# A change to a kernel

A Trainium2 kernel in raw Bass. Each change is traced through the code before it is run; then its result is given, and at the end why.

## The kernel

This version passes the check below. Parts that the changes do not touch are left out, as marked.

~~~python
from contextlib import ExitStack
import concourse.bass as bass
from concourse import mybir
F32 = mybir.dt.float32
BF16 = mybir.dt.bfloat16
F16 = mybir.dt.float16
I32 = mybir.dt.int32
ALU = mybir.AluOpType
ACT = mybir.ActivationFunctionType
AX_X = mybir.AxisListType.X
PE, DVE = mybir.EngineType.PE, mybir.EngineType.DVE
ds = bass.ds
# ... lines 13 to 17 left out
DW = D + 2
HE = H * DW
NB = -(-N // P)
NPAD = NB * P
TAIL = N - (NB - 1) * P
EC = 125
COLS = E // EC
CU = 8
# ... lines 26 to 34 left out
GS = 2
GROUPS = -(-((E + N + NB * (GS * P - 1)) // (GS * P)) // 16) * 16
# ... lines 37 to 39 left out
CROW = CT + 1
CR = H * CROW
# ... lines 42 to 62 left out
def later(g, n=1):
    return not isinstance(g, int) or g >= n
def reused(j):
    return later(j)
def snapped(eng, value):
    return value if isinstance(value, int) else eng.snap(value)
def pipeline(eng, groups, stages, unroll=2, number=False):
    ahead, behind = max(lead for lead, _ in stages), min(lead for lead, _ in stages)
    def at(turn, s):
        numbers = {}
        for lead, fn in stages:
            q = s + lead
            if isinstance(turn, int) and not 0 <= unroll * turn + q < groups:
                continue
            if not number:
                fn(turn + q // unroll, q % unroll)
                continue
            if q not in numbers:
                numbers[q] = snapped(eng, unroll * turn + q)
            fn(turn + q // unroll, q % unroll, numbers[q])
    first = -(-(unroll - behind) // unroll)
    last = (groups - ahead) // unroll
    for t in range(-ahead, unroll * first):
        at(t // unroll, t % unroll)
    with eng.Fori(first, last) as i:
        for s in range(unroll):
            at(i, s)
    for t in range(unroll * last, groups - behind):
        at(t // unroll, t % unroll)
class Carver:
    def __init__(self, area):
        self.area, self.at = area, 0
    def __call__(self, words, dtype=F32, parts=P):
        assert self.at + words <= self.area.shape[1], (self.at, words, self.area.shape)
        v = self.area[0:parts, self.at:self.at + words]
        self.at += words
        return v if dtype == F32 else v.bitcast(dtype)
class Core:
    def __init__(self, nc, ctx):
# ... lines 102 to 115 left out
        self.valid = sb("valid", [P, NB], F32)
        self.ident = sb("ident", [P, P], F32)
# ... lines 118 to 128 left out
        self.psum = ctx.enter_context(nc.psum_tensor("bank", [P, 8 * 512], F32))
        self.bank = [self.psum[:, i * 512:(i + 1) * 512] for i in range(8)]
        def dram(name, shape, dt):
            return nc.dram_tensor(name, shape, dt, kind="Internal").ap()
        self.rec_d = dram("rec_by_dst", [SLOTS, 2], I32)
        self.lo_edge = dram("lo_edge", [COLS * P], F16)
        self.lo_slot = dram("lo_slot", [SLOTS], BF16)
        self.lo_slot_src = dram("lo_slot_src", [T_SRC * P], BF16)
        self.block_d = dram("block_d", [TILES], I32)
        self.block_s = dram("block_s", [TILES], I32)
        self.xl = dram("xl_table", [NPAD, HE], F32)
        self.kv = dram("kv_table", [NPAD, KV], F32)
        self.gates = dram("gates", [TILES, 4 * P], F32)
        self.rowgates = dram("rowgates", [2, TILES], F32)
        self.passing = []
    def sem(self, name):
        s = self.nc.alloc_semaphore(name)
        self.passing.append(s)
        return s
    def gather_sem(self, name):
        return self.ctx.enter_context(self.nc.semaphore(name))
    def recycle(self):
        with self.nc.Block() as block:
            @block.sync
            def _(sp):
                for s in self.passing:
                    sp.sem_clear(s)
        for s in self.passing:
            self.nc.release_semaphore(s)
        self.passing = []
def constants(k, io, by_src):
    nc = k.nc
    cut = Carver(k.node)
    row_i, part_i, tile_i = cut(P, I32), cut(1, I32), cut(TG, I32)
    fill_d = cut(2 * SLOTROW, I32)
    node_f, long_i = cut(NB), cut(T_SRC, I32)
    made, filled, order, stored = k.sem("c_iota"), k.sem("c_fill"), k.sem("c_order"), k.sem("c_stored")
    with nc.Block() as block:
        @block.gpsimd
        def _(pool):
            nc.gpsimd.iota(row_i, pattern=[[1, P]], base=0, channel_multiplier=0).then_inc(made, 1)
            nc.gpsimd.iota(part_i, pattern=[[1, 1]], base=0, channel_multiplier=1).then_inc(made, 1)
            nc.gpsimd.iota(tile_i, pattern=[[1, TG]], base=0, channel_multiplier=TG).then_inc(made, 1)
            nc.gpsimd.iota(k.node_i[:, :], pattern=[[P, NB]], base=0, channel_multiplier=1).then_inc(made, 1)
            nc.gpsimd.iota(long_i, pattern=[[1, T_SRC]], base=0, channel_multiplier=0).then_inc(made, 1)
        @block.vector
        def _(dve):
            do = Order(dve, order)
            do(nc.vector.memset(fill_d, 0))
            nc.vector.memset(fill_d.rearrange("p (s f) -> p s f", f=2)[:, :, 1:2], PAD_KEY).then_inc(filled, 1)
            dve.wait_ge(made, 5)
            do(nc.vector.tensor_copy(k.iota_f[:, :], row_i))
            do(nc.vector.tensor_copy(k.iota_b[:, :], row_i))
            do(nc.vector.tensor_copy(by_src.iota, long_i[0:EC, :]))
            do(nc.vector.tensor_copy(k.part_f[:, :], part_i))
            do(nc.vector.tensor_copy(k.tile_f[:, :], tile_i))
            do(nc.vector.tensor_copy(node_f, k.node_i[:, :]))
            do(nc.vector.tensor_scalar(k.valid[:, :], node_f, float(N), None, ALU.is_lt))
            do(nc.vector.tensor_scalar(k.ident[:, :], k.iota_f[:, :], k.part_f[:, 0:1], None, ALU.is_equal))
            do(nc.vector.tensor_scalar(k.upper[:, :], k.iota_f[:, :], k.part_f[:, 0:1], None, ALU.is_gt))
            do(nc.vector.tensor_scalar(k.lower[:, :], k.iota_f[:, :], k.part_f[:, 0:1], None, ALU.is_lt))
            do(nc.vector.memset(k.ones[:, :], 1.0))
        @block.sync
        def _(sp):
            sp.wait_ge(filled, 1)
            sp.dma_start(k.rec_d.rearrange("(p s) f -> p (s f)", p=P), fill_d).then_inc(stored, 16)
            sp.wait_ge(stored, 16)
def sort_by_dst(k, io, beside):
    nc = k.nc
    cut = Carver(k.node)
    HALF = CU // 2
    raw = {"src": cut(CU * EC, I32, RROWS), "dst": cut(CU * EC, I32, RROWS)}
    rows = {"src": cut(CU * EC, F32, RROWS), "dst": cut(CU * EC, F32, RROWS)}
    lo_i = cut(CU * EC, I32, RROWS)
    lo_b = cut(CU * P // 2, F16, RROWS)
    key = {"src": cut(COLS, F32, EC), "dst": cut(COLS, F32, EC)}
# ... lines 205 to 212 stand in the diff
    self_rec = far(2 * NB, I32).rearrange("p (b f) -> p b f", f=2)
    blk_f, blk_i = cut(TG), cut(TG, I32)
    junk = cut(NB)
    W = HALF * NB
    oh_lo = [cut(HALF * P // 2, BF16).rearrange("p (u m) -> p u m", u=HALF) for _ in range(2)]
    oh_hi = [cut(W // 2, BF16, EC) for _ in range(2)]
    hi3 = [v.rearrange("p (u m) -> p u m", u=HALF) for v in oh_hi]
    lo_bc = [cut(HALF * P, F16) for _ in range(HALF)]
    oh_loT = [cut(HALF * P // 2, F16) for _ in range(4)]
    coarse, fine = [cut(W // 2, F16) for _ in range(2)], [cut(W // 2, F16) for _ in range(2)]
    earlier = [cut(HALF * P // 2, BF16) for _ in range(2)]
    prod = [cut(W, F32, EC) for _ in range(2)]
    eye, off = cut(P // 2, F16), cut(HALF * P // 2, F16)
    one_row, middle_row = cut(P // 2, F16, 1), cut(W // 2, F16, 1)
    records = Records(k, beside.pay)
    pos_d = records.pos
    def one_hot_rows(out, part, col, width):
        shape = [EC, HALF, width]
        return nc.vector.tensor_tensor(out, k.iota_b[0:EC, 0:width].unsqueeze(1).to_broadcast(shape),
                                       part[:, ds(col, HALF)].unsqueeze(2).to_broadcast(shape), ALU.is_equal)
    loaded, order, lo_ready = k.sem("k_loaded"), k.sem("k_order"), k.sem("k_lo_ready")
    rows_ready, turned, stored, keys_done = k.sem("k_rows"), k.sem("k_turned"), k.sem("k_stored"), k.sem("k_copied")
    with nc.Block() as block:
        @block.sync
        def _(sp):
            for name in ("dst", "src"):
                sp.dma_start(raw[name], io[name].rearrange("(r e) -> r e", r=RROWS)).then_inc(loaded, 16)
            sp.wait_ge(lo_ready, 1)
            sp.dma_start(k.lo_edge.rearrange("(r e) -> r e", r=RROWS), lo_b).then_inc(stored, 16)
            sp.wait_ge(stored, 16)
        @block.vector
        def _(dve):
            do = Order(dve, order)
            dve.wait_ge(loaded, 32)
            nc.vector.tensor_copy(rows["dst"], raw["dst"]).then_inc(rows_ready, 1)
            nc.vector.tensor_copy(rows["src"], raw["src"]).then_inc(rows_ready, 1)
            do(nc.vector.memset(lo_b, float(2 * P)))
            do(nc.vector.tensor_scalar(lo_i, raw["dst"], P - 1, None, ALU.bitwise_and))
            nc.vector.tensor_copy(lo_b.rearrange("p (c e) -> p c e", e=P)[:, :, 0:EC],
                                  lo_i.rearrange("p (c e) -> p c e", e=EC)).then_inc(lo_ready, 1)
            for n, name in enumerate(("dst", "src")):
                for half in range(2):
                    dve.wait_ge(turned, 2 * n + half + 1)
                    dst = key[name].rearrange("p (r g) -> p g r", g=CU)[:, 4 * half:4 * half + 4, :]
                    do(nc.vector.tensor_copy(dst, k.bank[2 * n + half][0:EC, 0:4 * RROWS].rearrange("p (g r) -> p g r", g=4)))
            do(nc.vector.tensor_copy(beside.pay[:, :, 0], key["src"]))
            do(nc.vector.tensor_copy(beside.pay[:, :, 1], key["dst"]))
            do(nc.vector.tensor_copy(key_i, key["dst"]))
            do(nc.vector.tensor_scalar(part_i, key_i, P - 1, None, ALU.bitwise_and))
            do(nc.vector.tensor_copy(lo, part_i))
            do(nc.vector.tensor_scalar(part_i, key_i, 7, None, ALU.logical_shift_right))
            do(nc.vector.tensor_copy(hi, part_i))
            beside.key_blocks(do, key["src"])
        @block.tensor
        def _(pe):
            for n, name in enumerate(("dst", "src")):
                pe.wait_ge(rows_ready, n + 1)
                for half in range(2):
                    for g in range(4):
                        c = (4 * half + g) * EC
                        last = nc.tensor.transpose(k.bank[2 * n + half][0:EC, g * RROWS:(g + 1) * RROWS],
                                                   rows[name][:, c:c + EC], k.ident[0:RROWS, 0:RROWS])
# ... lines 275 to 288 stand in the diff
                    dve.wait_ge(oh_free[s], HU // 2 * i + n // 2 + 1)
                    c = HU * HALF * i + n * HALF
                    one_hot_rows(oh_lo[s][0:EC], lo, c, P)
                    one_hot_rows(hi3[s], hi, c, NB).then_inc(oh_ready[s], 1)
        @block.scalar
        def _(act):
            beside.count(act)
# ... lines 296 to 302 stand in the diff
                for n in range(HU):
# ... lines 304 to 310 stand in the diff
    blk_ready, stored, scattered = k.sem("t_blk"), k.sem("t_stored"), k.gather_sem("t_scat")
    with nc.Block() as block:
# ... lines 313 to 322 stand in the diff
                                       ALU.add))
            do(nc.vector.memset(one_row, 1.0))
            do(nc.vector.memset(middle_row, float(MIDDLE)))
            dve.wait_ge(summed, 1)
            block_tiles(k, do, k.bank[1][:, 0:NB], tot_i, tiles_f, tend, tbase, blk_f, blk_i, junk, GS)
            nc.vector.tensor_copy(blk_i, blk_f).then_inc(blk_ready, 1)
            do(nc.vector.scalar_tensor_tensor(out=start, in0=tbase, scalar=float(P), in1=k.bank[2][:, 0:NB],
                                              op0=ALU.mult, op1=ALU.add))
# ... lines 331 to 340 stand in the diff
        @block.tensor
        def _(pe):
            pe.wait_ge(cnt_ready, 1)
            nc.tensor.matmul(k.bank[1][:, 0:NB], k.ones[:, :], cnt, start=True, stop=True)
            nc.tensor.matmul(k.bank[2][:, 0:NB], k.upper[:, :], cnt, start=True, stop=True).then_inc(summed, 1)
        @block.sync
        def _(sp):
            sp.wait_ge(blk_ready, 1)
            sp.dma_start(k.block_d.rearrange("(p g) -> p g", p=P), blk_i).then_inc(stored, 16)
            sp.wait_ge(stored, 16)
    bc_ready = [k.sem(f"r_bc{s}") for s in range(HALF)]
    names = ("init", "coarse", "fine", "onehotT", "onehot", "flipped", "lo_rows", "matched", "earlier", "updated", "looked",
# ... lines 353 to 359 stand in the diff
    move_on_vector, move_on_scalar, move_on_tensor, move_on_sync = beside.permute()
    norm_on_sync, norm_on_scalar, norm_on_tensor, norm_on_vector, wait_features = norm_parts(
        k, k.feat[:, -2 * COLS - 4 * P:-2 * COLS], k.y2, k.node[:, 0:NPAD], k.node[:, NPAD:2 * NPAD], io["x"], "0")
    table_on_sync, table_on_scalar, table_on_tensor, table_on_vector = table_parts(*layer_tables(k, io, 1))
    sorted_src = k.sem("r_sorted")
    R = CU
    with nc.Block() as block:
        @block.sync
        def _(sp):
            def load_keys(j, s):
                if s % 2:
                    return
                h = R * j + s
                if reused(j):
                    sp.wait_ge(ohT_ready, h - R + 2)
                sp.dma_start(lo_bc[s // 2], k.lo_edge[ds(h * (HALF * P), 2 * HALF * P)].partition_broadcast(P)
                             ).then_inc(bc_ready[s // 2], 16)
            pipeline(sp, halves, [(0, load_keys)], R)
            beside.on_sync(sp)
            move_on_sync(sp)
            sp.sem_inc(sorted_src, 1)
            norm_on_sync(sp)
            table_on_sync(sp)
        @block.scalar
# ... lines 384 to 396 stand in the diff
                if later(h, 2):
                    act.wait_ge(updated, h - 1)
                nc.scalar.copy(oh_lo[s % 2].rearrange("p u m -> p (u m)"), flip[s % 2]).then_inc(lo_set, 1)
            def mark_earlier(j, s):
                h = R * j + s
                act.wait_ge(matched, h + 1)
# ... lines 403 to 409 stand in the diff
            wait_features(act)
# ... lines 411 to 417 stand in the diff
                if later(h, 2):
                    pe.wait_ge(lo_set, h - 1)
                for u in range(HALF):
                    last = nc.tensor.matmul(flip[s % 2][:, u * P:(u + 1) * P], oh_loT[s % 4][:, u * P:(u + 1) * P], eye,
                                            start=True, stop=True)
                last.then_inc(flipped, 1)
            def match_keys(j, s):
                h = R * j + s
                if later(h, 2):
                    pe.wait_ge(earlier_set, h - 1)
                nc.tensor.matmul(match[s % 2], eye, off, start=True, stop=True)
                for u in range(HALF):
                    keys = oh_loT[s % 4][:, u * P:(u + 1) * P]
                    last = nc.tensor.matmul(match[s % 2][:, u * P:(u + 1) * P], keys, keys, start=False, stop=True,
                                            skip_group_check=True)
                last.then_inc(matched, 1)
            def keep_clock(j, s):
                for _ in range(1):
                    nc.tensor.matmul(k.bank[2], eye, off, start=True, stop=True)
            def update(j, s):
                h = R * j + s
                pe.wait_ge(hi_set, h + 1)
# ... lines 440 to 446 stand in the diff
                h = R * j + s
                if later(h, 2):
                    pe.wait_ge(multiplied, h - 1)
                nc.tensor.matmul(look[s % 2], one_row, middle_row, start=True, stop=True)
                for u in range(HALF):
                    for part in (coarse, fine):
                        nc.tensor.matmul(look[s % 2][:, u * NB:(u + 1) * NB], oh_loT[s % 4][:, u * P:(u + 1) * P],
                                         part[s % 2][:, u * NB:(u + 1) * NB], start=False, stop=True, skip_group_check=True)
            def count_earlier(j, s):
                h = R * j + s
                pe.wait_ge(earlier_set, h + 1)
                for u in range(HALF):
                    last = nc.tensor.matmul(look[s % 2][:, u * NB:(u + 1) * NB], earlier[s % 2][0:EC, u * P:(u + 1) * P],
                                            hi3[s % 2][:, u, :], start=False, stop=True, skip_group_check=True)
                last.then_inc(looked, 1)
            pipeline(pe, halves, [(1, flip_keys), (1, match_keys), (0, keep_clock), (0, update), (0, look_up), (0, count_earlier)], R)
            beside.on_tensor(pe)
            move_on_tensor(pe)
            norm_on_tensor(pe)
            table_on_tensor(pe)
        @block.vector
        def _(dve):
            def high_rows(j, s):
                h = R * j + s
                if later(h, 2):
                    dve.wait_ge(looked, h - 1)
                    dve.wait_ge(multiplied, h - 1)
                one_hot_rows(hi3[s % 2], hi, snapped(dve, HALF * h), NB).then_inc(hi_set, 1)
            def key_columns(j, s):
                h = R * j + s
                if later(h, 4):
                    dve.wait_ge(looked, h - 3)
                dve.wait_ge(bc_ready[s // 2], 16 * j + 16)
                part = lo_bc[s // 2][:, s % 2 * HALF * P:(s % 2 + 1) * HALF * P]
                nc.vector.tensor_scalar(oh_loT[s % 4], part, k.part_f[:, 0:1], None, ALU.is_equal).then_inc(ohT_ready, 1)
            def split_table(j, s):
                h = R * j + s
# ... lines 484 to 490 stand in the diff
                if later(h, 2):
                    dve.wait_ge(ranked, h - 1)
                nc.vector.tensor_tensor(prod[s % 2], look[s % 2][0:EC, :], oh_hi[s % 2], ALU.mult).then_inc(multiplied, 1)
            def slots(j, s):
                h = R * j + s
                dve.wait_ge(multiplied, h + 1)
# ... lines 497 to 503 stand in the diff
            norm_on_vector(dve)
            table_on_vector(dve)
        @block.gpsimd
        def _(pool):
            for b in range(NB):
                n = P if b < NB - 1 else TAIL
                pool.indirect_dma_start(k.rec_d, bass.IndirectOffsetOnAxis(ap=self_pos[0:n, b:b + 1], axis=0),
                                        self_rec[0:n, b, :], None).then_inc(scattered, 16)
            records.write(pool, ranked)
            pool.wait_ge(scattered, 16 * NB)
class Records:
    def __init__(self, k, pay):
        self.k, self.pay = k, pay
        self.pos = k.gather_col[0:EC, 0:COLS]
        self.written = [k.gather_sem(f"r_written{s}") for s in range(DEEP)]
    def write(self, pool, ranked):
        k = self.k
        for c in range(COLS):
            n, turn = c % DEEP, c // DEEP
            if c % 4 == 0:
                pool.wait_ge(ranked, c // 4 + 1)
                pool.nop(nofuse=True)
            if turn:
                pool.wait_ge(self.written[n], 16 * turn)
                pool.nop(nofuse=True)
            pool.indirect_dma_start(k.rec_d, bass.IndirectOffsetOnAxis(ap=self.pos[:, c:c + 1], axis=0),
                                    self.pay[:, c, :], None).then_inc(self.written[n], 16)
        for n in range(DEEP):
            pool.wait_ge(self.written[n], 16 * (COLS // DEEP))
def block_tiles(k, do, total, tot_i, tiles_f, tend, tbase, blk_f, blk_i, junk, whole=1):
    nc = k.nc
    do(nc.vector.tensor_scalar(tot_i, total, float(whole * P - 1), None, ALU.add))
    do(nc.vector.tensor_scalar(tot_i, tot_i, 6 + whole, None, ALU.logical_shift_right))
    do(nc.vector.tensor_copy(tiles_f, tot_i))
    if whole > 1:
        do(nc.vector.tensor_scalar(tiles_f, tiles_f, float(whole), None, ALU.mult))
    do(nc.vector.tensor_tensor_scan(tend, k.ones[:, 0:NB], tiles_f, 0.0, ALU.mult, ALU.add))
    do(nc.vector.tensor_tensor(tbase, tend, tiles_f, ALU.subtract))
    for g in range(TG):
        do(nc.vector.tensor_scalar(junk, tend, k.tile_f[:, g:g + 1], None, ALU.is_le, ALU.add,
                                   accum_out=blk_f[:, g:g + 1]))
    do(nc.vector.tensor_scalar(blk_f, blk_f, float(NB - 1), None, ALU.min))
class SortBySrc:
    def __init__(self, k):
        self.k = k
        cut = Carver(k.feat)
        self.key_i, self.hi = cut(COLS, I32, EC), cut(COLS, F32, EC)
        self.away = [cut(COLS, F32, EC) for _ in range(2)]
        self.oh = [cut(COLS, F32, EC) for _ in range(2)]
        self.rank = cut(COLS, F32, EC)
        self.term = [cut(COLS, F32, EC) for _ in range(2)]
        self.lane, self.first = cut(NB, F32, EC), cut(NB, F32, EC)
        self.tot_i, self.tiles_f, self.tend, self.tbase = cut(NB, I32), cut(NB), cut(NB), cut(NB)
        self.blk_f, self.blk_i, self.junk = cut(TG), cut(TG, I32), cut(NB)
        self.pay = k.feat[0:EC, -2 * COLS:].bitcast(I32).rearrange("p (c f) -> p c f", f=2)
        self.iota = cut(T_SRC // 2, F16, EC)
        self.pos_i, self.part_i, self.dst_i = cut(COLS, I32, EC), cut(COLS, I32, EC), cut(COLS, I32, EC)
        self.lane_f, self.tile_f = cut(COLS, F32, EC), cut(COLS, F32, EC)
        self.piece = [cut(COLS, F32, EC) for _ in range(2)]
        self.to_tile = [cut(T_SRC // 2, F16, EC) for _ in range(MOVE)]
        self.to_lane = [cut(P, F16, EC) for _ in range(MOVE)]
        self.at_lane = [cut(P // 2, F16, EC) for _ in range(MOVE)]
        names = ("order", "away", "counted", "summed", "blk", "stored", "based", "oh", "term", "kept")
        (self.order, self.away_ready, self.counted, self.summed, self.blk_ready, self.stored, self.based, self.oh_ready,
         self.term_ready, self.kept) = (k.sem(f"s_{n}") for n in names)
        self.halves = [slice(0, COLS // 2), slice(COLS // 2, COLS)]
        self.total = [k.bank[0][0:EC, 0:COLS // 2], k.bank[1][0:EC, 0:COLS // 2]]
    def key_blocks(self, do, src_key):
        nc = self.k.nc
        do(nc.vector.tensor_copy(self.key_i, src_key))
        do(nc.vector.tensor_scalar(self.key_i, self.key_i, 7, None, ALU.logical_shift_right))
        do(nc.vector.tensor_copy(self.hi, self.key_i))
    def one_hot(self, act, n, b, out, **sums):
        nc, k, away = self.k.nc, self.k, self.away[n % 2]
        nc.scalar.activation(away, self.hi, ACT.Abs, scale=-1.0, bias=k.iota_f[0:EC, b:b + 1]).then_inc(self.away_ready, 1)
# ... lines 579 to 593 left out
    def on_vector(self, dve):
        k, nc, rank = self.k, self.k.nc, self.rank
        do = Order(dve, self.order)
        dve.wait_ge(self.summed, 1)
        block_tiles(k, do, k.bank[2][:, 0:NB], self.tot_i, self.tiles_f, self.tend, self.tbase, self.blk_f, self.blk_i,
                    self.junk)
        nc.vector.tensor_copy(self.blk_i, self.blk_f).then_inc(self.blk_ready, 1)
        do(nc.vector.scalar_tensor_tensor(out=self.first, in0=self.tbase[0:EC, :], scalar=float(P),
                                          in1=k.bank[2][0:EC, NB:2 * NB], op0=ALU.mult, op1=ALU.add))
# ... lines 603 to 612 left out
        for half, total in zip(self.halves, self.total):
            do(nc.vector.tensor_copy(self.pos_i[:, half], total))
    def on_tensor(self, pe):
# ... lines 616 to 620 left out
        for b in range(NB):
            pe.wait_ge(self.term_ready, b + 1)
            for half, total in zip(self.halves, self.total):
                last = nc.tensor.matmul(total, k.ident[0:EC, 0:EC], self.term[b % 2][:, half], start=b == 0, stop=True,
# ... lines 625 to 631 left out
    def permute(self):
# ... lines 633 to 635 left out
        cut = Carver(k.node)
        zero = cut(half // 2, F16, EC)
        low_f, high_f, both = cut(T_SRC), cut(T_SRC), cut(T_SRC, I32)
# ... lines 639 to 643 left out
        def on_vector(dve):
# ... lines 645 to 658 left out
            def shape(j, s, c):
                if later(c, MOVE):
# ... lines 661 to 666 left out
            pipeline(dve, COLS, [(0, shape)], MOVE, True)
# ... lines 668 to 690 left out
        def on_tensor(pe):
# ... lines 692 to 704 left out
            pipeline(pe, COLS, [(0, move)], MOVE, True)
            pe.wait_ge(lo_set, 1)
            for n in range(len(rows)):
                t = min(P, T_SRC - n * P)
                last = nc.tensor.transpose(k.bank[4 + n // 4][0:t, n % 4 * P:(n % 4 + 1) * P],
                                           k.lo_src[:, n * P:n * P + t], k.ident[:, :])
                if n % 4 == 3 or n == len(rows) - 1:
                    last.then_inc(turned, 1)
        def on_scalar(act):
            def scale(j, s, c):
                act.wait_ge(lane_set, c + 1)
                if later(c, MOVE):
# ... lines 717 to 721 left out
            pipeline(act, COLS, [(0, scale)], MOVE, True)
# ... lines 723 to 731 left out
def slot_tables(k, rec, block_dram, gathered, key, tag):
    nc = k.nc
    cut = Carver(k.wide)
# ... lines 735 to 744 left out
    of_group, moves, stay, at = cut(GROUPS, F32, 1), cut(GROUPS, F32, 1), cut(GROUPS, F32, 1), cut(GROUPS, F32, 1)
# ... lines 746 to 750 left out
    with nc.Block() as block:
# ... lines 752 to 768 left out
        def _(dve):
# ... lines 770 to 785 left out
            do(nc.vector.tensor_scalar(at, of_group, float(-NB), float(HE), ALU.add, ALU.mult))
            do(nc.vector.tensor_tensor(at, at, moves, ALU.mult))
            do(nc.vector.tensor_scalar(k.into_col[:, :], at, float(SPARE), None, ALU.add))
# ... lines 789 to 822 left out
        def _(pe):
            pe.wait_ge(rows_ready, 1)
            for n, rows in enumerate((node_f, lo_f)):
                for half, (g0, g1) in enumerate(((0, 4), (4, TG))):
                    for g in range(g0, g1):
                        last = nc.tensor.transpose(k.bank[2 * n + half][:, (g - g0) * P:(g - g0 + 1) * P],
                                                   rows[:, g * P:(g + 1) * P], k.ident[:, :])
# ... lines 830 to 848 left out
def center(k, do, dve, x, xc, square, mean, rstd, eps, sq_ready, squared, var_ready, rooted):
# ... lines 850 to 852 left out
    do(nc.vector.tensor_reduce(mean, x3, AX_X, ALU.add))
    do(nc.vector.tensor_scalar(mean, mean, 1.0 / D, None, ALU.mult))
    nc.vector.tensor_tensor(xc3, x3, mean.unsqueeze(2).to_broadcast([P, NB, D]), ALU.subtract).then_inc(sq_ready, 1)
    dve.wait_ge(squared, 1)
    do(nc.vector.tensor_reduce(rstd, square.rearrange("p (b d) -> p b d", d=D), AX_X, ALU.add))
# ... lines 858 to 863 left out
def norm_parts(k, work, x, rows, scratch, load, tag):
    nc = k.nc
    cut = Carver(work)
# ... lines 867 to 877 left out
    def on_scalar(act):
# ... lines 879 to 887 left out
        pipeline(act, NB, [(0, relu)])
    def on_tensor(pe):
        def turn(j, s):
# ... lines 891 to 893 left out
            nc.tensor.transpose(k.bank[s][:, 0:P], stage[s], k.ident[:, :]).then_inc(turned[s], 1)
        pipeline(pe, NB, [(0, turn)])
    def on_vector(dve):
        do = Order(dve, order)
# ... lines 898 to 905 left out
        pipeline(dve, NB, [(0, keep)])
# ... lines 907 to 912 left out
    on_sync, on_scalar, on_tensor, on_vector, _ = norm_parts(k, k.work, x, rows, scratch, load, tag)
# ... lines 914 to 920 left out
def table_parts(k, gathered_w, local_ws, gather_w, local_w, table, local, bias_rows, att, tag):
    nc = k.nc
    cut = Carver(k.work)
# ... lines 924 to 933 left out
    def on_sync(sp):
        for at, group in ((0, gathered_w), (gather_w, local_ws)):
            for v in group:
                if att is None:
                    sp.dma_start(w[:, at:at + v.shape[1]], v).then_inc(loaded, 16)
                else:
                    sp.dma_start(by_head(w[:, at:at + HE])[:, :, 0:D], v.rearrange("p (h d) -> p h d", h=H)
                                 ).then_inc(loaded, 16)
                at += v.shape[1]
# ... lines 943 to 950 left out
        pipeline(sp, NB, [(0, store)])
        for s in range(2):
            sp.wait_ge(stored[s], 16 * ((NB + 1 - s) // 2))
    def on_tensor(pe):
# ... lines 955 to 963 left out
        pipeline(pe, NB, [(0, products)])
    def on_scalar(act):
        def take(j, s):
            if reused(j):
                act.wait_ge(done[s], j)
            nc.scalar.copy(stage[s], k.hT[:, ds((2 * j + s) * P, P)]).then_inc(staged[s], 1)
        def copy(j, s):
            act.wait_ge(done[s], j + 1)
            if reused(j):
                act.wait_ge(stored[s], 16 * j)
            nc.scalar.copy(out[s], k.bank[s][:, 0:gather_w]).then_inc(copied[s], 1)
        pipeline(act, NB, [(1, take), (0, copy)])
    def on_vector(dve):
        do = Order(dve, order)
# ... lines 978 to 981 left out
        if att is not None:
            by_att = out[0][:, 0:HD].rearrange("p (h d) -> p h d", h=H)
            for v in (by_head(w[:, 0:HE]), by_head(w[:, HE:2 * HE]), by_head(bias[0])):
                do(nc.vector.tensor_tensor(by_att, v[:, :, 0:D], att_bc.rearrange("p (h d) -> p h d", h=H), ALU.mult))
                do(nc.vector.tensor_reduce(v[:, :, D], by_att, AX_X, ALU.add))
# ... lines 987 to 995 left out
        pipeline(dve, NB, [(0, keep)])
# ... lines 997 to 1004 left out
def gat_edges(k, att, tag):
    nc = k.nc
    groups, U = GROUPS, 2 * CG
    V = 4
    W = GS * HE
    cut = Carver(k.wide)
    ring = cut(U * W)
    ring4 = ring.rearrange("p (t h w) -> p t h w", h=H, w=DW)
    z = [cut(W) for _ in range(V)]
# ... lines 1014 to 1036 left out
    names = ("loaded", "order", "preset", "picked", "looked", "added", "weighed", "reduced", "placed", "weighted",
             "byvec", "summed", "acced", "fixed")
    (loaded, order, preset, picked, looked, added, weighed, reduced, placed, weighted, byvec, summed, acced,
# ... lines 1040 to 1046 left out
    with nc.Block() as block:
        @block.gpsimd
        def _(pool):
            def gather(j, s):
# ... lines 1051 to 1055 left out
                for u in range(GS):
                    at = s * W + u * HE
                    n = s % CG * GS + u
                    pool.indirect_dma_start(ring[:, at:at + HE], None, k.xl,
                                            bass.IndirectOffsetOnAxis(ap=index[s // CG][:, n:n + 1], axis=0)
                                            ).then_inc(gathered[s], 16)
            pipeline(pool, groups, [(0, gather)], U)
        @block.sync
        def _(sp):
# ... lines 1065 to 1075 left out
            def load_keys(j, s):
# ... lines 1077 to 1079 left out
                if later(g, 4):
# ... lines 1081 to 1084 left out
            def load_gates(j, s):
# ... lines 1086 to 1091 left out
                for h in range(H):
                    sp.dma_start(gate[n][h * CROW:h * CROW + CT, :], k.gates[ds(chunk(j, s) * CT, CT), :]
                                 ).then_inc(gate_set[n], 16)
                    for d in range(2):
                        at = d * CR + h * CROW + 1 - d
                        sp.dma_start(rowgate[n][0:1, at:at + CT], k.rowgates[d:d + 1, ds(chunk(j, s) * CT, CT)]
                                     ).then_inc(gate_set[n], 16)
            pipeline(sp, groups, [(12, load_index), (8, load_keys), (0, load_gates)], U)
        @block.tensor
        def _(pe):
            def look(j, s):
# ... lines 1103 to 1105 left out
                if later(g, 2):
# ... lines 1107 to 1114 left out
                last.then_inc(looked, 1)
            def sums(j, s):
# ... lines 1117 to 1120 left out
                if later(g, 2):
                    pe.wait_ge(acced, g - 1)
                for u in range(GS):
                    at = s * W + u * HE
                    last = nc.tensor.matmul(sums_in[s % 2], place[s % 2][:, u * P:(u + 1) * P], ring[:, at:at + HE],
                                            start=u == 0, stop=u == GS - 1)
                last.then_inc(summed, 1)
            def turn(j, s):
# ... lines 1129 to 1132 left out
                if later(c):
                    pe.wait_ge(shifted, c)
                pe.nop(nofuse=True)
                nc.tensor.transpose(rows_in, score[s // CG], k.ident[:, :]).then_inc(turned, 1)
            def turn_ends(j, s):
# ... lines 1138 to 1141 left out
                nc.tensor.transpose(ends_in[0], fwd[:, P - 1:P], k.ident[0:CR, 0:CR])
                nc.tensor.transpose(ends_in[1], bwd[:, 0:1], k.ident[0:CR, 0:CR]).then_inc(endsT, 1)
            def turn_carry(j, s):
# ... lines 1145 to 1148 left out
                nc.tensor.transpose(init_in[0], cfwd[:, 0:CR], k.ident[0:1, 0:1])
                nc.tensor.transpose(init_in[1], cbwd[:, 1:CR + 1], k.ident[0:1, 0:1]).then_inc(carryT, 1)
            def turn_back(j, s):
# ... lines 1152 to 1155 left out
                if later(c):
                    pe.wait_ge(weights, c)
                pe.nop(nofuse=True)
                nc.tensor.transpose(cols_in, ex, k.ident[0:CR, 0:CR])
                nc.tensor.matmul(fade_in, k.ones[0:1, :], fade, start=True, stop=True).then_inc(back, 1)
            pipeline(pe, groups, [(-2, turn), (2, look), (-2, turn_ends), (-12, sums), (-2, turn_carry), (-3, turn_back)], U)
        @block.scalar
        def _(act):
            def exps(j, s):
# ... lines 1165 to 1169 left out
                if later(c):
# ... lines 1171 to 1180 left out
            def reduce(j, s):
# ... lines 1182 to 1184 left out
                if s % CG == 0:
                    if later(c, 2):
# ... lines 1187 to 1189 left out
                for u in range(GS):
                    for h in range(H):
                        at = z[s % V][:, u * HE + h * DW:u * HE + (h + 1) * DW]
                        to = h * CROW + s % CG * GS + u
                        last = nc.scalar.activation(at, at, ACT.Copy, accum_out=score[s // CG][:, to:to + 1])
                last.then_inc(reduced, 1)
            pipeline(act, groups, [(-3, exps), (-11, weight), (0, reduce)], U)
        @block.vector
        def _(dve):
# ... lines 1199 to 1213 left out
            def picks(j, s):
# ... lines 1215 to 1218 left out
                if later(g, 4):
                    dve.wait_ge(looked, g - 2)
# ... lines 1221 to 1227 left out
            def add(j, s):
                g = U * j + s
                dve.wait_ge(gathered[s], 16 * GS * j + 16 * GS)
                dve.wait_ge(looked, g + 1)
                if later(g, V):
                    dve.wait_ge(reduced, g - V + 1)
                nc.vector.tensor_tensor(z[s % V].rearrange("p (u e) -> p u e", u=GS), pair[s % 2][:, :, 0:HE],
                                        ring[:, s * W:(s + 1) * W].rearrange("p (u e) -> p u e", u=GS), ALU.add
# ... lines 1236 to 1242 left out
            def places(j, s):
                g = U * j + s
                if later(g, 2):
# ... lines 1246 to 1255 left out
            def add_up(j, s):
                g = U * j + s
                at_start = not later(g)
# ... lines 1259 to 1265 left out
                if later(g):
# ... lines 1267 to 1306 left out
            def spread_fwd(j, s):
# ... lines 1308 to 1311 left out
                nc.vector.scalar_tensor_tensor(out=drop, in0=by_chunk(ends[:, 0:CR])[:, :, 0], scalar=gate[n][0:1, 0:1],
                                               in1=by_chunk(cbwd[:, 0:CR])[:, :, 0], op0=ALU.subtract, op1=ALU.subtract
# ... lines 1314 to 1326 left out
            def shift_rows(j, s):
# ... lines 1328 to 1331 left out
                if later(c):
                    dve.wait_ge(exped, c)
                nc.vector.tensor_tensor(shift, rows_in, peak, ALU.subtract).then_inc(shifted, 1)
# ... lines 1335 to 1346 left out
            pipeline(dve, groups, [(-13, add_up), (-2, scans), (-3, shift_rows), (1, add), (-2, sequence), (-11, places),
# ... lines 1348 to 1353 left out
def node_layer(k, row_biases, mats, outs, tag):
    nc = k.nc
    cut = Carver(k.work)
# ... lines 1357 to 1368 left out
    with nc.Block() as block:
# ... lines 1370 to 1378 left out
        def _(pe):
            pe.wait_ge(loaded, 16 * n_loads)
            def turn(j, s):
# ... lines 1382 to 1384 left out
                for h in range(H):
                    last = nc.tensor.transpose(k.bank[s][:, h * P:(h + 1) * P], rows[s][:, h * P:(h + 1) * P], k.ident[:, :])
# ... lines 1387 to 1396 left out
            pipeline(pe, NB, [(1, turn), (0, products)])
        @block.scalar
        def _(act):
            def copy(j, s):
                act.wait_ge(turned[s], j + 1)
                if reused(j):
                    act.wait_ge(done[s], j)
                nc.scalar.copy(turned_rows[s], k.bank[s][:, 0:HD]).then_inc(copied[s], 1)
            pipeline(act, NB, [(0, copy)])
        @block.vector
        def _(dve):
# ... lines 1408 to 1435 left out
            pipeline(dve, NB, [(2, biased), (0, keep)])
def batch_norm(k, y, gamma, beta, scale, shift, tag):
    nc = k.nc
    cut = Carver(k.work[:, 0:400])
# ... lines 1440 to 1443 left out
    with nc.Block() as block:
# ... lines 1445 to 1452 left out
        def _(dve):
# ... lines 1454 to 1464 left out
            do(nc.vector.tensor_tensor(shift, cols[:, 1:2], shift, ALU.subtract))
# ... lines 1466 to 1485 left out
def residual_rows(k, io, scale, shift):
    nc = k.nc
    cut = Carver(k.work)
# ... lines 1489 to 1492 left out
    with nc.Block() as block:
# ... lines 1494 to 1498 left out
        def _(act):
# ... lines 1500 to 1504 left out
            pipeline(act, NB, [(0, relu)])
        @block.tensor
        def _(pe):
            def turn(j, s):
# ... lines 1509 to 1511 left out
                nc.tensor.transpose(k.bank[s][:, 0:P], stage[s], k.ident[:, :]).then_inc(turned[s], 1)
            pipeline(pe, NB, [(0, turn)])
        @block.vector
        def _(dve):
            nc.vector.memset(xr[:, (NB - 1) * D:NB * D], 0.0).then_inc(cleared, 1)
            dve.wait_ge(loaded, 32)
            def add(j, s):
                at = ds((2 * j + s) * P, P)
                dve.wait_ge(turned[s], j + 1)
                nc.vector.tensor_tensor(k.y2[:, at], k.bank[s][:, 0:P], xr[:, at], ALU.add).then_inc(kept[s], 1)
            pipeline(dve, NB, [(0, add)])
def edge_attention(k, q_area, acc):
# ... lines 1524 to 1526 left out
    cut = Carver(k.wide)
# ... lines 1528 to 1538 left out
    names = ("cleared", "picked", "looked", "mult", "att", "clip", "exp", "weighed", "summed", "added")
    cleared, picked, looked, multiplied, att_set, clipped, exped, weighed, summed, added = (k.sem(f"f_{n}") for n in names)
    with nc.Block() as block:
        @block.gpsimd
        def _(pool):
            def gather(j, s):
                g = U * j + s
                pool.wait_ge(index_set[s], 16 * j + 16)
                if later(g, U):
# ... lines 1548 to 1552 left out
            pipeline(pool, groups, [(0, gather)], U)
        @block.sync
        def _(sp):
# ... lines 1556 to 1564 left out
            pipeline(sp, groups, [(0, load)], U)
        @block.tensor
        def _(pe):
            def look(j, s):
# ... lines 1569 to 1571 left out
                if later(g, 2):
                    pe.wait_ge(multiplied, g - 1)
                for u, at in enumerate(columns):
                    last = nc.tensor.matmul(k.bank[s % 2][:, u * P:(u + 1) * P], pick[s % 2][:, u * P:(u + 1) * P],
                                            q_area[:, ds(at, D)], start=True, stop=True)
                last.then_inc(looked, 1)
            def sums(j, s):
                g = U * j + s
                pe.wait_ge(weighed, g + 1)
                if later(g):
# ... lines 1582 to 1585 left out
            pipeline(pe, groups, [(2, look), (0, sums)], U)
        @block.scalar
        def _(act):
            def weights(j, s):
                g = U * j + s
                act.wait_ge(clipped, g + 1)
                if later(g, 2):
# ... lines 1593 to 1595 left out
            pipeline(act, groups, [(0, weights)], U)
        @block.vector
        def _(dve):
            nc.vector.memset(acc, 0.0).then_inc(cleared, 1)
            dve.wait_ge(cleared, 1)
            def picks(j, s, g):
                dve.wait_ge(lo_ready[s], 16 * j + 16)
                if later(g, 2):
                    dve.wait_ge(looked, g - 1)
                nc.vector.tensor_scalar(pick[s % 2], lo_bc[s], k.part_f[:, 0:1], None, ALU.is_equal).then_inc(picked, 1)
            def multiply(j, s, g):
                dve.wait_ge(gathered[s], 16 * G * j + 16 * G)
                dve.wait_ge(looked, g + 1)
                keys = kv[s].rearrange("p (u d) -> p u d", u=G)[:, :, 0:D]
                if later(g, 2):
# ... lines 1611 to 1614 left out
            def reduce(j, s, g):
                dve.wait_ge(multiplied, g + 1)
                if later(g, 2):
                    dve.wait_ge(exped, g - 1)
                nc.vector.tensor_reduce(att[s % 2], prod[s % 2].rearrange("p (q d) -> p q d", d=D // LH), AX_X,
# ... lines 1620 to 1623 left out
            def places(j, s, g):
                first = snapped(dve, g * G)
                if later(g, 2):
# ... lines 1627 to 1640 left out
            def add(u):
                def fn(j, s, g):
                    dve.wait_ge(summed, tile[0] + (u + 1))
                    if u > 0 or later(g):
# ... lines 1645 to 1648 left out
            pipeline(dve, groups, [(2, multiply), (0, find_columns), (0, add(0)), (2, reduce), (0, add(1)),
# ... lines 1650 to 1652 left out
    cut = Carver(k.work)
# ... lines 1654 to 1735 left out
~~~

## The check

Each version is built for the chip and then run in the instruction-level simulator with its race detector on. The run must end, and the outputs must be finite and agree with the reference within bounds. A version can fail by a data race, a semaphore race, a deadlock, NaN or inf, wrong values, a read of memory that it has not written, or a refusal by the build. The simulator fills memory that was never written with NaN and refuses most reads of bytes that still belong to an earlier tile.

## Change 1, to the kernel above

~~~diff
--- before.py
+++ after.py
@@ -205,8 +205,9 @@
     key_i = cut(COLS, I32, EC)
     part_i = cut(COLS, I32, EC)
     lo, hi = cut(COLS // 2, BF16, EC), cut(COLS // 2, BF16, EC)
-    cnt4, cnt, start = cut(HALF * NB), cut(NB), cut(NB)
-    table0 = cut(HALF * NB)
+    CLASSES = 2 * HALF
+    cnt8, cnt, start = cut(CLASSES * NB), cut(NB), cut(NB)
+    table0 = cut(CLASSES * NB)
     tot_i, tiles_f, tend, tbase = cut(NB, I32), cut(NB), cut(NB), cut(NB)
     far = Carver(k.feat[:, -2 * COLS - 4 * P - 3 * NB:-2 * COLS - 4 * P])
     self_pos = far(NB, I32)
@@ -275,14 +276,14 @@
                     last.then_inc(turned, 1)
     oh_ready = [k.sem(f"h_ready{s}") for s in range(2)]
     oh_free, blank = [k.sem(f"h_free{s}") for s in range(2)], k.sem("h_blank")
-    counts = k.bank[0][:, 0:W]
+    counts = k.bank[0][:, 0:2 * W]
     halves = COLS // HALF
     HU = 8
     with nc.Block() as block:
         @block.vector
         def _(dve):
-            nc.vector.memset(cnt4[:, NB:W], 0.0)
-            nc.vector.tensor_copy(cnt4[:, 0:NB], k.valid[:, :]).then_inc(blank, 1)
+            nc.vector.memset(cnt8[:, NB:2 * W], 0.0)
+            nc.vector.tensor_copy(cnt8[:, 0:NB], k.valid[:, :]).then_inc(blank, 1)
             with dve.Fori(0, halves // HU) as i:
                 for n in range(HU):
                     s = n % 2
@@ -296,7 +297,7 @@
         @block.tensor
         def _(pe):
             pe.wait_ge(blank, 1)
-            nc.tensor.matmul(counts, k.ident[:, :], cnt4, start=True, stop=True)
+            nc.tensor.matmul(counts, k.ident[:, :], cnt8, start=True, stop=True)
             for s in range(2):
                 pe.sem_inc(oh_free[s], 1)
             with pe.Fori(0, halves // HU) as i:
@@ -304,7 +305,8 @@
                     s = n % 2
                     pe.wait_ge(oh_ready[s], HU // 2 * i + n // 2 + 1)
                     for u in range(HALF):
-                        last = nc.tensor.matmul(counts[:, u * NB:(u + 1) * NB], oh_lo[s][0:EC, u, :], hi3[s][:, u, :],
+                        at = s * W + u * NB
+                        last = nc.tensor.matmul(counts[:, at:at + NB], oh_lo[s][0:EC, u, :], hi3[s][:, u, :],
                                                 start=False, stop=True, skip_group_check=True)
                     last.then_inc(oh_free[s], 1)
     order, cnt_ready, summed = k.sem("t_order"), k.sem("t_cnt"), k.sem("t_summed")
@@ -313,10 +315,8 @@
         @block.vector
         def _(dve):
             do = Order(dve, order)
-            do(nc.vector.tensor_copy(cnt4, counts))
-            do(nc.vector.tensor_tensor(cnt, cnt4[:, 0:NB], cnt4[:, NB:2 * NB], ALU.add))
-            do(nc.vector.tensor_tensor(junk, cnt4[:, 2 * NB:3 * NB], cnt4[:, 3 * NB:W], ALU.add))
-            nc.vector.tensor_tensor(cnt, cnt, junk, ALU.add).then_inc(cnt_ready, 1)
+            do(nc.vector.tensor_copy(cnt8, counts))
+            nc.vector.tensor_reduce(cnt, cnt8.rearrange("p (u m) -> p m u", m=NB), AX_X, ALU.add).then_inc(cnt_ready, 1)
             do(nc.vector.tensor_copy(eye, k.ident[:, :]))
             off3 = off.rearrange("p (u e) -> p u e", u=HALF)
             do(nc.vector.tensor_scalar(off3, k.upper[:, :].unsqueeze(1).to_broadcast([P, HALF, P]), -1.0, None,
@@ -331,10 +331,10 @@
             do(nc.vector.scalar_tensor_tensor(out=table0[:, 0:NB], in0=start, scalar=-float(MIDDLE), in1=k.valid[:, :],
                                               op0=ALU.add, op1=ALU.add))
             do(nc.vector.scalar_tensor_tensor(out=table0[:, NB:2 * NB], in0=start, scalar=-float(MIDDLE),
-                                              in1=cnt4[:, 0:NB], op0=ALU.add, op1=ALU.add))
-            for u in range(2, HALF):
+                                              in1=cnt8[:, 0:NB], op0=ALU.add, op1=ALU.add))
+            for u in range(2, CLASSES):
                 do(nc.vector.tensor_tensor(table0[:, u * NB:(u + 1) * NB], table0[:, (u - 1) * NB:u * NB],
-                                           cnt4[:, (u - 1) * NB:u * NB], ALU.add))
+                                           cnt8[:, (u - 1) * NB:u * NB], ALU.add))
             do(nc.vector.tensor_copy(self_rec[:, :, 0], k.node_i[:, :]))
             do(nc.vector.tensor_copy(self_rec[:, :, 1], k.node_i[:, :]))
             do(nc.vector.tensor_copy(self_pos, start))
@@ -353,7 +353,8 @@
              "multiplied", "ranked")
     (inited, coarse_set, fine_set, ohT_ready, hi_set, flipped, lo_set, matched, earlier_set, updated, looked, multiplied,
      ranked) = (k.sem(f"r_{n}") for n in names)
-    run = k.bank[3][:, 0:W]
+    tables = k.bank[3][:, 0:2 * W]
+    run = [tables[:, n * W:(n + 1) * W] for n in range(2)]
     look = [k.bank[4 + n][:, 0:W] for n in range(2)]
     match = [k.bank[6 + n][:, 0:HALF * P] for n in range(2)]
     flip = [k.bank[n][:, 0:HALF * P] for n in range(2)]
@@ -384,13 +385,12 @@
         def _(act):
             def round_table(j, s):
                 h = R * j + s
-                if later(h):
-                    act.wait_ge(updated, h)
+                if later(h, 2):
+                    act.wait_ge(updated, h - 1)
+                    act.wait_ge(looked, h - 1)
                 else:
                     act.wait_ge(inited, 1)
-                if later(h, 2):
-                    act.wait_ge(looked, h - 1)
-                nc.scalar.copy(coarse[s % 2], run).then_inc(coarse_set, 1)
+                nc.scalar.copy(coarse[s % 2], run[s % 2]).then_inc(coarse_set, 1)
             def keep_rows(j, s):
                 h = R * j + s
                 act.wait_ge(flipped, h + 1)
@@ -403,7 +403,7 @@
                 if later(h, 2):
                     act.wait_ge(looked, h - 1)
                 nc.scalar.activation(earlier[s % 2], match[s % 2], ACT.Relu).then_inc(earlier_set, 1)
-            pipeline(act, halves, [(0, round_table), (1, keep_rows), (1, mark_earlier)], R)
+            pipeline(act, halves, [(1, round_table), (1, keep_rows), (1, mark_earlier)], R)
             beside.on_scalar(act)
             move_on_scalar(act)
             norm_on_scalar(act)
@@ -411,7 +411,7 @@
             table_on_scalar(act)
         @block.tensor
         def _(pe):
-            nc.tensor.matmul(run, k.ident[:, :], table0, start=True, stop=True).then_inc(inited, 1)
+            nc.tensor.matmul(tables, k.ident[:, :], table0, start=True, stop=True).then_inc(inited, 1)
             def flip_keys(j, s):
                 h = R * j + s
                 pe.wait_ge(ohT_ready, h + 1)
@@ -440,7 +440,7 @@
                 pe.wait_ge(lo_set, h + 1)
                 pe.wait_ge(fine_set, h + 1)
                 for u in range(HALF):
-                    last = nc.tensor.matmul(run[:, u * NB:(u + 1) * NB], oh_lo[s % 2][0:EC, u, :], hi3[s % 2][:, u, :],
+                    last = nc.tensor.matmul(run[s % 2][:, u * NB:(u + 1) * NB], oh_lo[s % 2][0:EC, u, :], hi3[s % 2][:, u, :],
                                             start=False, stop=True, skip_group_check=True)
                 last.then_inc(updated, 1)
             def look_up(j, s):
@@ -484,7 +484,7 @@
                 dve.wait_ge(coarse_set, h + 1)
                 if later(h, 2):
                     dve.wait_ge(looked, h - 1)
-                nc.vector.tensor_tensor(fine[s % 2], run, coarse[s % 2], ALU.subtract).then_inc(fine_set, 1)
+                nc.vector.tensor_tensor(fine[s % 2], run[s % 2], coarse[s % 2], ALU.subtract).then_inc(fine_set, 1)
             def read_table(j, s):
                 h = R * j + s
                 dve.wait_ge(looked, h + 1)
@@ -497,7 +497,7 @@
                 with nc.allow_low_precision(reason="a slot is a whole number below 2**24"):
                     nc.vector.tensor_reduce(pos_d[:, ds(HALF * h, HALF)], prod[s % 2].rearrange("p (u m) -> p u m", u=HALF),
                                             AX_X, ALU.add).then_inc(ranked, 1)
-            pipeline(dve, halves, [(0, split_table), (-1, read_table), (2, key_columns), (-1, slots), (1, high_rows)], R)
+            pipeline(dve, halves, [(-1, read_table), (1, split_table), (2, key_columns), (-1, slots), (1, high_rows)], R)
             beside.on_vector(dve)
             move_on_vector(dve)
             dve.wait_ge(sorted_src, 1)
~~~

### Trace

1. The hunks in diff order.
 - `cnt4` and `table0` (`HALF * NB` words) become `cnt8` and `table0` of `CLASSES * NB`, carved from `k.node`.
 - `counts` widens to `k.bank[0][:, 0:2 * W]`, and the memset and copy follow it.
 - The seeding matmul takes `cnt8`, and counting matmuls go to column `s * W + u * NB`.
 - The sum becomes one `tensor_reduce`.
 - The prefix loop runs to `CLASSES`.
 - `run` becomes two halves of `tables`, both in bank 3.
 - ACT `round_table` moves from lead 0 to lead 1, with waits `updated` h-1 and `looked` h-1.
 - The PE init writes `tables`, and `update` writes `run[s % 2]`.
 - DVE `split_table` reads `run[s % 2]` and moves from lead 0 to lead 1, after `read_table`.

2. Space: each of the two buffers grows by 4*NB words per partition. `NB` and the width of `k.node` are in left-out lines, so no total can be formed. 2*W columns must fit 512, meaning NB up to 64; the value of N is left out too.

3. Counting: does the class of a half agree in both passes? Counting uses `s = n % 2` with HU = 8, so half 8*i+n has parity n % 2. Ranking uses h = 8*j+s with index `s % 2`, the same parity. Class s*HALF+u in `cnt8` is column u of `run[s]`. Consistent.

4. Who writes `cnt8` before its first read? The memset covers NB to 2W and the copy covers 0 to NB. The copy carries `blank`, and PE waits for it. Both run on DVE without a wait between them, but they write disjoint columns in queue order. After counting, `tensor_copy(cnt8, counts)` runs in the next Block under `do`, and the reduce follows.

5. The reduce: `"p (u m) -> p m u"` with m = NB gives [P, NB, 8], and axis X sums the eight classes into `cnt`, fp32. `cnt_ready` now comes from it, and PE still waits 1. The prefix starts with table0[0] = start-MIDDLE+valid and table0[1] = start-MIDDLE+cnt8[0]. `cnt8[0]` includes the valid self record, so later classes follow on without gaps. Values hold.

6. Accumulation bits: init with start=True over all 2*W columns sets them in bank 3, and later updates use start=False. The counting seed does the same in bank 0. No second start=True is shown on bank 3 in this block's main loop, since `keep_clock` writes bank 2.

7. Pipeline shape on ACT: all leads are now 1, so ahead = behind = 1. With R = 8, `first` = ceil(7/8) = 1. The prologue runs t = -1 to 7: t = -1 gives turn -1, s = 7, q = 8, so fn(0, 0). The tail ends at groups-2, so its last call is h = groups-1. Every half is visited once.

8. Deadlock? `round_table(0)` and `round_table(1)` wait for `inited` only. For h = 2 it needs `updated` 1 and `looked` 1, that is PE half 0. PE `update(0)` needs `fine_set` 1 from split(0), which sits in DVE step -1 and needs `coarse_set` 1. `update(1)` needs split(1), whose coarse copy is ACT step 0. At a middle h, DVE step h runs read_table(h-1), then split(h+1). The latter needs coarse(h+1), hence update(h-1) and looked h, all from PE step h-1. No cycle.

9. Reuse of `coarse` and `fine`: coarse(h) overwrites the slot read by look_up(h-2) and split(h-2). `looked` >= h-1 means count_earlier(h-2) is done, and look_up(h-2) and fine(h-2) precede that. split(h) has the same wait. Closed.

10. Same bytes of `run`: round(h) waits `updated` >= h-1, so update(h-2), the last writer of that half, is done. update(h) waits `fine_set` >= h+1, which follows coarse(h) and split(h). Ordered per half.

11. Does anything keep the two halves apart, since both are bank 3 on all 128 partitions? The Trainium skill's PSUM page says a TensorE write and a ScalarE or VectorE access to one bank and quadrant collide even at disjoint columns, and that the hardware does not arbitrate. Take h = 5. PE `update(4)` writes `run[0]`. Its waits are `hi_set` 5, `lo_set` 5 and `fine_set` 5, all met by work for halves up to 4. ACT `round_table(5)` reads `run[1]`, waiting `updated` 4 and `looked` 4, so only update(3) and count_earlier(3).

12. Could another chain order those two? Before update(4), PE step 4 issues flip_keys(5), waiting `ohT_ready` 6 and `lo_set` 4, then match_keys(5), waiting `earlier_set` 4. ACT order is round(4), keep_rows(4), mark_earlier(4), round(5), so those waits reach only items before round(5). In the other direction round(5) waits for nothing of update(4). Neither is ordered: ACT read against PE write in bank 3.

13. DVE too: split(5) needs `coarse_set` 6 and `looked` 4. update(4) needs `fine_set` 5, which is split(4). So split(5)'s read of bank 3 is unordered with update(4)'s write. In the old code round(h) waited `updated` h, split(h) waited its coarse copy, and update(h) waited `fine_set` h+1, so bank 3 had one user at a time. The removed wait `updated` h was that guard.

14. ACT against DVE: round(6) waits `updated` 5 and `looked` 5, while split(5) may still be reading; update(4) does not depend on split(5). This is another unordered pair in bank 3. The sister buffers `look`, `match` and `flip` each take a separate bank per parity, so the same exposure does not arise there.

15. Is it likely in time? After count_earlier(3), PE has eight flip and match products, the `off` product and `keep_clock` before update(4). ACT and DVE start their reads of bank 3 at about the same signal. split(5) follows coarse(5), and ACT may be delayed by mark_earlier(4), so overlap recurs over many halves.

16. Weighing: values, counts and progress hold. The fault met first is the unordered bank 3 sharing of `update(h)` with `round_table(h+1)` and `split_table(h+1)`, missing order on every schedule, though overlap in time depends on it. Forecast: a PSUM bank conflict reported as a data race. The remaining doubt is whether disjoint columns in one bank are reported.

Verdict before the run: it fails with a data race (chance of passing: 30 in 100).

### Result

The version failed with a data race.

~~~text
PsumBankConflict: PSUM bank conflict (core 0): Activation READ(bank) and the earlier PE WRITE(bank) both use PSUM bank 3, partitions 0-31, and nothing orders them: the earlier instruction is PE instruction #843 and engine Activation is only synchronized with PE instructions through #829.
Prior Instruction I-1613 :  PE Matmult out=[dt.float32@bank_set+1683:[[4096, 128], [1, 49]]] in=[dt.bfloat16@node_area_set+22481:[[39000, 125], [1, 49]], dt.bfloat16@node_area_set+21694:[[39000, 125], [1, 128]]] start_tensor_calc=False stop_tensor_calc=True tile_size=(128, 128) tile_position=(0, 0)  update:S[r_updated]++1
Current Instruction I-821 : ACT TensorCopy wait:S[r_init]>=1 out=[dt.float16@node_area_set+29066:[[39000, 128], [1, 196]]] in=[dt.float32@bank_set+1732:[[4096, 128], [1, 196]]]  update:S[r_coarse]++1
~~~

## Trying a fix

Steps 11 and 12 found it. I-1613 writes `run[0]` at 1536+147 with `r_updated`; I-821, waiting only `r_init`>=1, reads `run[1]` at 1536+196: `update(0)` beside `round_table(1)` in bank 3. Repair: separate banks; `keep_clock` leaves bank 2 for `look`'s, behind `multiplied`.

~~~diff
--- before.py
+++ after.py
@@ -354,6 +354,5 @@
     (inited, coarse_set, fine_set, ohT_ready, hi_set, flipped, lo_set, matched, earlier_set, updated, looked, multiplied,
      ranked) = (k.sem(f"r_{n}") for n in names)
-    tables = k.bank[3][:, 0:2 * W]
-    run = [tables[:, n * W:(n + 1) * W] for n in range(2)]
+    run = [k.bank[2 + n][:, 0:W] for n in range(2)]
     look = [k.bank[4 + n][:, 0:W] for n in range(2)]
     match = [k.bank[6 + n][:, 0:HALF * P] for n in range(2)]
@@ -412,5 +411,7 @@
         @block.tensor
         def _(pe):
-            nc.tensor.matmul(tables, k.ident[:, :], table0, start=True, stop=True).then_inc(inited, 1)
+            for n in range(2):
+                last = nc.tensor.matmul(run[n], k.ident[:, :], table0[:, n * W:(n + 1) * W], start=True, stop=True)
+            last.then_inc(inited, 1)
             def flip_keys(j, s):
                 h = R * j + s
@@ -433,6 +434,9 @@
                 last.then_inc(matched, 1)
             def keep_clock(j, s):
+                h = R * j + s
+                if later(h, 2):
+                    pe.wait_ge(multiplied, h - 1)
                 for _ in range(1):
-                    nc.tensor.matmul(k.bank[2], eye, off, start=True, stop=True)
+                    nc.tensor.matmul(k.bank[4 + s % 2], eye, off, start=True, stop=True)
             def update(j, s):
                 h = R * j + s
~~~

Each parity of `run` now has its own bank, where `updated`, `coarse_set` and `fine_set` already order its users. `keep_clock` waits for `multiplied` h-1, which comes from PE half h-2, so no cycle forms; `look_up` then overwrites its product. No on-chip space is added. The remaining risk is left-out code in `beside` or `move_on_tensor` touching bank 2 early, though PE reaches both after its last `fine_set` wait. A pass is likely. Chance of passing: 88 in 100.

The patched version passed the check.

The pass confirms that separate banks for the two parities, with `keep_clock` moved, leave nothing for the detector; it was not run on a chip. This cures the fault and keeps the whole change. The `multiplied` wait now stands before `keep_clock`. For every half but the last it adds little: `flip_keys(h+1)`, earlier in PE's queue, waits for `ohT_ready` h+2, and DVE issues that `key_columns(h+1)` after `read_table(h-2)`. For the last half no `flip_keys(h+1)` exists, so the new wait supplies the order. No run tested that hunk alone. "`look_up` then overwrites its product" holds for 196 of 512 columns; the printed `look` views of this loop do not reach the others.

## Why change 1 failed

Deciding rule, from the message and the Trainium skill's PSUM page: ordering goes by bank and 32-partition quadrant, not columns. Before the change `act.wait_ge(updated, h)`, with the coarse copy and `fine_set` h + 1, kept bank 3 to one user at a time. A chip would be harmed if the accesses overlap: the page reports the collision error and wrong read data even at disjoint columns.

The trace in hindsight. Step 2 is wrong in placing `NB` in the left-out lines, since `NB = -(-N // P)` is printed and only the values of N and P are missing. Steps 11 and 12 decided the case and hold. The trace worked h = 4 and 5; the message names the first such pair, 0 and 1, where ACT waits only for `inited`.

The result settles step 16's doubt: disjoint columns of one bank are reported. It also gives NB = 49, so step 2's 2*W is 392, within 512. Step 15's estimate of overlap in time was a guess; the message rests on missing order alone.

Steps 13 and 14 named further pairs, `split_table(5)` with `update(4)` and `round_table(6)` with `split_table(5)`. The message does not name them. The patched version has neither, since neighbouring halves use banks 2 and 3.

To carry over. When an accumulator is split by parity to let one engine run a half ahead, check that the two parts lie in different PSUM banks, or at least in different 32-partition quadrants; at disjoint columns of one bank and quadrant, any two accesses by different engines still need an order.
